# A change to a kernel

A Trainium2 kernel in raw Bass. Each change is traced through the code before it is run; then its result is given, and at the end why.

## The inputs

The reference program's inputs, by name, type and shape:

~~~text
x: float32 [32, 64, 256]
ctx_512: float32 [32, 1601, 64]
L0_xattn_Wq: float32 [256, 256]
L0_xattn_Wkv_expand: float32 [512, 64]
L0_xattn_Wout: float32 [256, 256]
L0_attn_Wq: float32 [256, 2048]
L0_attn_Wk: float32 [256, 512]
L0_attn_Wv: float32 [256, 512]
L0_attn_Wo: float32 [2048, 256]
L0_ffn_norm_w: float32 [256]
L0_ffn_w_gv: float32 [2048, 256]
L0_ffn_w_out: float32 [256, 1024]
~~~

## The kernel

This version passes the check below. Parts that the changes do not touch are left out, as marked.

~~~python
from contextlib import ExitStack
import numpy as np
import concourse.bass as bass
from concourse import mybir
F32 = mybir.dt.float32
F32R = mybir.dt.float32r
BF16 = mybir.dt.bfloat16
ALU = mybir.AluOpType
ACT = mybir.ActivationFunctionType
AX = mybir.AxisListType
ADD_ALL = bass.bass_isa.ReduceOp.add
P = 128
BATCH, SQ, D = 32, 64, 256
L = 64
ROWS = BATCH * SQ
TILES = ROWS // P
CT = 4
CHUNKS = TILES // CT
CR = CT * P
CB = CR // SQ
KD = D // P
XH, XD = 16, 16
# ... lines 23 to 25 left out
AH, AG, AD = 16, 4, 128
PAIRS = AH // 2
GH = AH // AG
FH = 4 * D
FK = FH // P
# ... lines 31 to 42 stand in the diff
    with es:
        def sb(name, shape, dt=F32):
            return es.enter_context(nc.sbuf_tensor(name, shape, dt))
        def sem(name):
            return es.enter_context(nc.semaphore(name))
        xres = sb("xres", [P, TILES, D])
        ident = sb("ident", [P, P])
# ... lines 50 to 55 left out
        round_bias = sb("round_bias", [P, 1])
        unround_bias = sb("unround_bias", [P, 1])
# ... lines 58 to 60 left out
        mv = sb("mv", [P, TILES, 2])
        veps = sb("veps", [P, 4, TILES])
        rstd = sb("rstd", [P, 4, TILES])
        hn = sb("hn", [P, CT, D])
# ... lines 65 to 73 left out
        wgv = sb("wgv", [P, KD, 2 * FH], BF16)
        wdown = sb("wdown", [P, FK, D], BF16)
        sc_sb = sb("sc_sb", [P, 2, 1024])
# ... lines 77 to 82 left out
        wscale = sb("wscale", [P, 2])
        winv = sb("winv", [P, 2])
        with ExitStack() as p1:
            def sb1(name, shape, dt=F32):
                return p1.enter_context(nc.sbuf_tensor(name, shape, dt))
# ... lines 88 to 94 left out
            xwout = sb1("xwout", [P, KD, D])
            vbd = sb1("vbd", [P, CB, OCT, 2, XV])
            on_sb = sb1("on_sb", [P, 2, D])
            xoT = sb1("xoT", [P, KD, P])
        with ExitStack() as p2:
            def sb2(name, shape, dt=F32):
                return p2.enter_context(nc.sbuf_tensor(name, shape, dt))
            kT = sb2("kT", [P, AG, CR])
            v_sb = sb2("v_sb", [P, CT, AG * AD])
# ... lines 104 to 111 stand in the diff
            silu = sb3("silu", [P, 2, HALF])
            hid = sb3("hid", [P, 2, FH])
            hidr = sb3("hidr", [P, 2, FH])
            hidT = sb3("hidT", [P, 2, FH], BF16)
        psum = es.enter_context(nc.psum_tensor("psum", [P, 8, 512], F32))
# ... lines 117 to 125 left out
        s_pieceused = sem("piece_used")
# ... lines 127 to 140 left out
        s_rstd = sem("rstd_ready")
# ... lines 142 to 182 left out
        p2_pe = sem("p2_probsT_in_sbuf")
# ... lines 184 to 188 left out
        p2_yt = sem("p2_y_ready")
        p2_x = sem("p2_residual_updated")
# ... lines 191 to 196 stand in the diff
        p3_qe = sem("p3_rowsT_in_sbuf")
        p3_gv = sem("p3_gate_value_ready")
# ... lines 199 to 205 stand in the diff
        p3_o = sem("p3_down_ready")
        p3_r = sem("p3_residual_steps")
        p3_y = sem("p3_output_ready")
        qT1 = qT_sb[:, :].rearrange("p (m r) -> p m r", m=KD)
        qT2 = qT_sb[:, :].rearrange("p (e b q) -> p e b q", e=2, b=CB)
        xwq_raw = pT_sb[:, 0, 0:KD * D].rearrange("p (k n) -> p k n", k=KD)
# ... lines 212 to 218 stand in the diff
            return psum[:, i:i + n, :].rearrange("p b n -> p (b n)")
        def f32(ap):
            return ap.bitcast(F32)
        w_slices = [wgv[:, 0, :].bitcast(F32)[:, 0:2 * PIECE],
                    wdown[:, :, :].rearrange("p k n -> p (k n)").bitcast(F32)[:, 0:PIECE]]
        x_d = x.rearrange("(t p) c -> p t c", p=P)
        out_d = out.rearrange("(t p) c -> p t c", p=P)
        def has(c, o):
            return not isinstance(c, int) or 0 <= c * CT + o < TILES
# ... lines 228 to 231 left out
        def o_rows(t, g, s, e):
            rows = t[:, g % 2, :, :].rearrange("p h (s t e q) -> p s e t h q", s=2, t=2, e=2)
            return rows[:, s, e, :, :, :]
        def projected(c, i, first):
            if i < 4 and first:
                return [], []
# ... lines 238 to 248 stand in the diff
        fo_flat = f_woutT.rearrange("(p k) n -> p (k n)", p=P)
        wq_d, wk_d, wv_d, wo_d, gv_d, fo_d = (k_on_p(w) for w in (a_wq, a_wk, a_wv, a_wo, f_wgvT, f_woutT))
        def cols(dram, sbuf_list, k, n0):
            return dram[:, k, n0:n0 + PIECE], [t[:, k, n0:n0 + PIECE] for t in sbuf_list]
        att_pieces = [cols(wq_d, (wq_hi, wq_lo), k, n) for k in range(KD) for n in range(0, AH * AD, PIECE)]
# ... lines 254 to 262 left out
        N_ATT, N_MLP = len(att_pieces), len(mlp_pieces)
        CHUNK_PIECES = N_ATT // CHUNKS
        def transpose(dst, src, idn):
            return nc.tensor.matmul(dst, src, idn, start=True, stop=True, is_transpose=True)
        block = es.enter_context(nc.Block())
        @block.sync
        def _(sp):
# ... lines 270 to 272 left out
            def load_piece(i):
                if i >= 2:
                    sp.wait_ge(s_pieceused, i - 1)
# ... lines 276 to 279 left out
            def spread_k(c, half):
                bs = slice(half * CB // 2, (half + 1) * CB // 2)
                for h in range(OCT):
                    rows = slice(h * XD, (h + 1) * XD)
                    sp.dma_start(kbd[rows, bs, :, h % HQ, :], kraw[rows, bs, :, :]).then_inc(p1_kbd[half], 16)
# ... lines 285 to 316 left out
        def _(pool):
            nc.gpsimd.memset(kbd[:, 0:CB // 2, :, :, :], 0.0).then_inc(s_kzero[0], 1)
            pool.wait_ge(s_power, 1)
            def inv_root(use, c, ready, n_uses=1):
                pool.wait_ge(s_mv, ready)
                sl = slice(c * CT, (c + 1) * CT)
                nc.gpsimd.tensor_tensor(rstd[:, use:use + n_uses, sl], veps[:, use:use + n_uses, sl],
                                        power[:, 0:n_uses * CT].rearrange("p (u t) -> p u t", u=n_uses),
                                        ALU.pow).then_inc(s_rstd, 1)
            def split(i):
                hi, lo = att_pieces[i][1]
                pool.wait_ge(s_piece[i % 2], 16 * (i // 2 + 1))
                nc.gpsimd.tensor_scalar(hi, stage[:, i % 2, :], 1.0, None, ALU.mult).then_inc(s_psplit, 1)
                pool.wait_ge(s_psplit, i + 1)
                nc.gpsimd.tensor_tensor(lo, stage[:, i % 2, :], f32(hi), ALU.subtract).then_inc(s_pieceused, 1)
# ... lines 332 to 344 left out
            pool.wait_ge(p1_s, TILES)
            inv_root(1, CHUNKS - 1, 2 * CHUNKS)
            pool.wait_ge(s_scale, 1)
            for i, (src, (dst,), which) in enumerate(mlp_pieces):
                n, b = N_ATT + i, (N_ATT + i) % 2
                pool.wait_ge(s_piece[b], 16 * (n // 2 + 1))
                st = stage[:, b, :]
                nc.gpsimd.tensor_scalar(st, st, winv[:, which:which + 1], 1.0,
                                        ALU.mult, ALU.min).then_inc(s_pq, 1)
                pool.wait_ge(s_pq, 2 * i + 1)
# ... lines 355 to 369 stand in the diff
                pool.wait_ge(p3_r, 2 * t + 1)
                nc.gpsimd.tensor_tensor(xres[:, t, :], xres[:, t, :], ln_sb[:, i, :],
                                        ALU.add).then_inc(p3_r, 1)
        @block.scalar
        def _(act):
            def load_ctx(c):
                for r in range(2):
                    act.dma_start(ctx_c[r * L:(r + 1) * L, :], ctxT[:, bass.ds(c * CR, CR)]).then_inc(s_ctx, 16)
# ... lines 378 to 380 left out
            act.dma_start(ident[:, :], c_ident).then_inc(s_ident, 16)
# ... lines 382 to 391 left out
            def k_front(c, banks=2):
                act.wait_ge(p1_k, c + 1)
                nc.scalar.copy(kraw[:, :, :, :].rearrange("p b m k -> p m b k"),
                               bank(banks, 2).rearrange("p (m b k) -> p m b k", m=KD, b=CB)).then_inc(p1_ke, 1)
            def v_front(c, banks=2):
# ... lines 397 to 401 left out
                for e in range(2):
                    rows = slice(e * SQ, (e + 1) * SQ)
# ... lines 404 to 422 left out
            def phase_1(c, more):
                for j in range(CT):
# ... lines 425 to 445 left out
                    if j == 0:
                        if has(c, -1):
                            act.wait_ge(s_abs, c * 2)
                        for w, flat in zip(w_slices, (gv_flat, fo_flat)):
                            n = w.shape[1]
                            act.dma_start(w, flat[:, bass.ds(c * n, n)]).then_inc(s_fpiece, 16)
                    if j == 2:
                        act.wait_ge(s_fpiece, c * 32 + 32)
                        for i, w in enumerate(w_slices):
                            nc.scalar.activation(w, w, ACT.Abs,
                                                 accum_out=wabs[:, i, bass.ds(c, 1)]).then_inc(s_abs, 1)
# ... lines 457 to 467 left out
            def v_front(c, j):
                act.wait_ge(p2_v, c * CT + j + 1)
                nc.scalar.copy(v_sb[:, j, :], bank(j % 2)).then_inc(p2_ve, 1)
            def evacuate_o(c, g, s, e):
                act.wait_ge(p2_o, (c * AG + g) * 2 + s + 1)
                nc.scalar.copy(o_rows(oT_hi, g, s, e),
                               bank(4 + e).rearrange("p (t h q) -> p t h q", t=2, h=GH)).then_inc(p2_oh, 1)
# ... lines 475 to 534 stand in the diff
                        evacuate_o(b, g, s, 0)
                        evacuate_o(b, g, s, 1)
                    act.wait_ge(p2_sh, c * PAIRS + i + 1)
# ... lines 538 to 543 stand in the diff
                                   ).then_inc(p2_pe, 1)
                    if i < 2:
                        v_front(c, 2 * i)
                        v_front(c, 2 * i + 1)
                    if i == PAIRS - 2 and more:
                        h_front_2(c + 1)
            phase_2(0, True, True)
# ... lines 551 to 567 stand in the diff
            nc.vector.memset(unround_bias[:, :], -ROUND)
            nc.vector.memset(power[:, :], -0.5).then_inc(s_power, 1)
# ... lines 570 to 573 left out
            def chunk_stats(use, first, n):
                for j in range(CT):
                    nc.vector.bn_stats(bn[:, j, :], xres[:, first + j, :]).then_inc(s_stat, 1)
# ... lines 577 to 586 left out
                nc.vector.tensor_scalar(mv[:, bass.ds(first, CT), :], mv_c[:, :, :],
                                        1.0, None, ALU.mult).then_inc(s_mv, 1)
            def normalise(use, it, done):
                for j in range(CT):
                    nc.vector.tensor_scalar(hn[:, j, :], xres[:, it * CT + j, :],
                                            mv[:, it * CT + j, 0:1], rstd[:, use, bass.ds(it * CT + j, 1)],
                                            ALU.subtract, ALU.mult).then_inc(done, 1)
            def per_head(ap, n):
                return ap.unsqueeze(2).to_broadcast([P, ap.shape[1], n])
            def low_half(hi_ready, lo_ready, banks, c):
                dve.wait_ge(hi_ready, c + 1)
                nc.vector.tensor_tensor(hT_lo[:, :, :].rearrange("p k r -> p (k r)"), bank(banks, 2),
                                        f32(hT_hi[:, :, :]).rearrange("p k r -> p (k r)"),
                                        ALU.subtract).then_inc(lo_ready, 1)
# ... lines 601 to 668 left out
            nc.vector.tensor_tensor(xwq_lo[:, :, :], xwq_raw, f32(xwq_hi[:, :, :]),
                                    ALU.subtract).then_inc(s_set_dve, 1)
# ... lines 671 to 688 left out
            def o_low(c, g, s, e):
                dve.wait_ge(p2_oh, (c * AG + g) * CT + 2 * s + e + 1)
                nc.vector.tensor_tensor(o_rows(oT_lo, g, s, e),
                                        bank(4 + e).rearrange("p (t h q) -> p t h q", t=2, h=GH),
                                        f32(o_rows(oT_hi, g, s, e)), ALU.subtract).then_inc(p2_ol, 1)
            def weight_scales():
                dve.wait_ge(s_tot, 1)
                nc.vector.tensor_reduce(wmean[:, :], wtot[:, :, :], AX.X, ALU.add).then_inc(s_set_dve, 1)
                dve.wait_ge(s_set_dve, 4)
                for i, n in enumerate((2 * FH * D, FH * D)):
                    last = nc.vector.tensor_scalar(wscale[:, i:i + 1], wmean[:, i:i + 1], 1.0 / n, 1e-5,
                                                   ALU.mult, ALU.max)
# ... lines 701 to 784 stand in the diff
                for i in range(PAIRS):
                    n = c * PAIRS + i
# ... lines 787 to 790 left out
                    nc.vector.tensor_reduce(small[:, 4, 0:CB], ps, AX.X, ALU.max).then_inc(p2_mx, 1)
                    dve.wait_ge(p2_mx, n + 1)
                    nc.vector.tensor_tensor(sc, ps, per_head(small[:, 4, 0:CB], SQ),
                                            ALU.subtract).then_inc(p2_sh, 1)
# ... lines 795 to 803 left out
                    nc.vector.tensor_reduce(small[:, 5, 0:CB], sc, AX.X, ALU.add).then_inc(p2_rs, 1)
                    dve.wait_ge(p2_rs, 2 * n + 1)
                    nc.vector.reciprocal(small[:, 6, 0:CB], small[:, 5, 0:CB]).then_inc(p2_rs, 1)
                    dve.wait_ge(p2_rs, 2 * n + 2)
                    nc.vector.tensor_tensor(sc, sc, per_head(small[:, 6, 0:CB], SQ),
                                            ALU.mult).then_inc(p2_p, 1)
# ... lines 810 to 819 left out
                    if i < PAIRS - 1 and not (first and i < 2):
# ... lines 821 to 823 left out
                    elif i == PAIRS - 1 and more:
# ... lines 825 to 830 stand in the diff
                        weight_scales()
                    if more and i == PAIRS - 3:
# ... lines 833 to 840 stand in the diff
                        evacuate_k(c + 1, 2)
# ... lines 842 to 859 stand in the diff
                nc.tensor.matmul(dst, w_hi, m_hi, start=k == 0, stop=False)
                nc.tensor.matmul(dst, w_lo, m_hi, start=False, stop=False)
                return nc.tensor.matmul(dst, w_hi, m_lo, start=False, stop=k == nk - 1)
            def transpose_rows(c, banks, normalised, done):
                for j in range(CT):
                    pe.wait_ge(normalised, c * CT + j + 1)
                    for k in range(KD):
                        last = transpose(psum[:, banks + k, j * P:(j + 1) * P], hn[:, j, k * P:(k + 1) * P],
                                         ident[:, :])
                last.then_inc(done, 1)
            def k_front(c, banks=2):
                pe.wait_ge(s_ctx, (c + 1) * 16 * 2)
                for m in range(KD):
                    rows = slice(m * L, (m + 1) * L)
# ... lines 874 to 876 left out
            def v_front(c, banks=2):
                w_par = xwv[:, :].rearrange("p (g e v) -> p e g v", e=2, v=XD)
                for q in range(CB // 2):
                    for r in range(2):
                        b, rows = r * (CB // 2) + q, slice(r * L, (r + 1) * L)
# ... lines 882 to 955 left out
            def project_q(c, h):
# ... lines 957 to 964 left out
                hs = slice(h * AD, (h + 1) * AD)
# ... lines 966 to 969 left out
            def phase_1(c, more):
                for j in range(CT):
# ... lines 972 to 978 left out
                    for r in range(2):
                        rows = slice(r * SQ, (r + 1) * SQ)
# ... lines 981 to 983 left out
                    for m in range(KD):
                        for r in range(2):
                            rows = slice(r * SQ, (r + 1) * SQ)
# ... lines 987 to 1041 left out
            def weight_v(c, g, s):
                pe.wait_ge(p2_pe, c * PAIRS + 2 * g + 2)
# ... lines 1044 to 1047 left out
                for t in (2 * s, 2 * s + 1):
                    for e in range(2):
                        rows = slice(e * SQ, (e + 1) * SQ)
# ... lines 1051 to 1054 left out
            def project_o(c, h):
                g = h // GH
                pe.wait_ge(p2_ol, (c * AG + g) * CT + CT)
                for m in range(KD):
                    ms = slice(m * P, (m + 1) * P)
                    last = three_passes(bank(6 + m), wo_hi[:, h, ms], wo_lo[:, h, ms],
# ... lines 1061 to 1127 stand in the diff
                    early, late = projected(c, i, first)
                    if first and i == 4:
                        pe.wait_ge(s_pieceused, N_ATT)
                    for b, g, s in attended(c, i, first):
                        weight_v(b, g, s)
                    pe.wait_ge(p2_qe, c * AH + 2 * i + 2)
                    for b in range(CB):
                        for e in range(2):
                            last = nc.tensor.matmul(
                                psum[e * SQ:(e + 1) * SQ, 3, b * SQ:(b + 1) * SQ],
# ... lines 1138 to 1141 left out
                        project(CHUNKS - 1, CT - 1)
                    if i == 4 and not first:
# ... lines 1144 to 1149 stand in the diff
                        project_q(c, 2 * i + 2)
                    turned = first and i == 3
                    if first and i == 3:
                        k_front_2(c, 3)
                    if i == PAIRS - 1 and more:
                        k_front_2(c + 1, 1)
                    elif i < PAIRS - 1 and not turned:
# ... lines 1157 to 1161 left out
                    if i == 0 and first:
                        v_front_2(c, 1)
# ... lines 1164 to 1172 stand in the diff
                                         ident[:, :])
                    last.then_inc(p2_pT, 1)
# ... lines 1175 to 1190 left out
                    if i == PAIRS - 2 and more:
                        pe.wait_ge(p2_qe, c * AH + AH)
                        transpose_rows(c + 1, 0, p2_hn, p2_hT)
            phase_2(0, True, True)
            for it in range(1, CHUNKS - 1):
                phase_2(it, False, True)
            phase_2(CHUNKS - 1, False, False)
            c, g, h = CHUNKS - 1, AG - 1, GH * (AG - 2)
# ... lines 1199 to 1215 stand in the diff
    causal = np.where(keys[None, :] <= (parts % SQ)[:, None], 0.0, -(2.0 - 2.0 ** -7) * 2.0 ** 127).astype(f32)
    inv = (f32(1.0) / f32(10000.0) ** (np.arange(0, AD, 2, dtype=f32) / f32(AD))).astype(f32)
# ... lines 1218 to 1249 left out
~~~

## The check

Each version is built for the chip and then run in the instruction-level simulator with its race detector on. The run must end, and the outputs must be finite and agree with the reference within bounds. A version can fail by a data race, a semaphore race, a deadlock, NaN or inf, wrong values, a read of memory that it has not written, or a refusal by the build. The simulator fills memory that was never written with NaN and refuses most reads of bytes that still belong to an earlier tile. The race detector takes semaphore waits and drains, with what follows from them, as order. Queue order serves between TensorE's matmuls and transposes, except in the row-tile case below; on another engine it does not order a compute instruction's write after an earlier compute instruction's read, whatever the distance. It also counts as data races, when nothing orders them, two engines on one PSUM bank and 32-partition quadrant, reads included; two matmuls from different row tiles of one tiling mode into one bank and quadrant; and two Pool instructions in which different Q7 cores both read or both write the same 16 partitions, the cores being counted from each operand's start partition. A wait on an engine's compute instruction covers its earlier compute instructions. Most reads of SBUF or PSUM bytes last written under another tensor's name are refused, padding included.

## Change 1, to the kernel above

~~~diff
--- before.py
+++ after.py
@@ -31,12 +31,13 @@
 HALF = FH // 2
 EPS = 1e-5
 QB = 127.0
-H0_MAX, H1_MAX, STEP, INV, WORTH = 0, 1, 2, 4, 6
+STEP, INV, WORTH = 0, 1, 2
 ROUND = 1.5 * 2.0 ** 23
 PIECE = 512
 U = 4
-AHEAD = 3
-FACTORS = 3
+UNITS = TILES // 2
+LATE = 3 * CT // 2 - 2
+SLOTS = 3 * CT
 def build(nc, x, ctxT, x_wqT, x_wkT, x_wvT, x_woutT, a_wq, a_wk, a_wv, a_wo, f_norm, f_wgvT, f_woutT,
           c_ident, c_causal, c_cosq, c_cosk, out):
     es = ExitStack()
@@ -104,8 +105,9 @@
             oT_hi = sb2("oT_hi", [P, 2, GH, CR], F32R)
             oT_lo = sb2("oT_lo", [P, 2, GH, CR], F32R)
             norm_w = sb2("norm_w", [P, D])
-            uT_sb = sb2("uT_sb", [P, 2, D], BF16)
-            rowf = sb2("rowf", [P, U, 8])
+            uT_sb = sb2("uT_sb", [P, SLOTS, D], BF16)
+            rowx = sb2("rowx", [P, 3, TILES])
+            rowf = sb2("rowf", [P, U, 4])
         with ExitStack() as p3:
             def sb3(name, shape, dt=F32):
                 return p3.enter_context(nc.sbuf_tensor(name, shape, dt))
@@ -191,6 +193,7 @@
         p3_n = sem("p3_rows_centred")
         p3_u = sem("p3_rows_weighted")
         p3_um = sem("p3_rows_max_ready")
+        p3_rf = sem("p3_row_factor_steps")
         p3_f = sem("p3_factor_steps")
         p3_t = sem("p3_rows_rounded")
         p3_qT = sem("p3_rows_transposed")
@@ -199,7 +202,6 @@
         p3_sg = sem("p3_silu_ready")
         p3_h = sem("p3_hidden_ready")
         p3_hm = sem("p3_hidden_max_ready")
-        p3_mm = sem("p3_hidden_max_joined")
         p3_t2 = sem("p3_hidden_rounded")
         p3_hT = sem("p3_hidden_transposed")
         p3_he = sem("p3_hiddenT_in_sbuf")
@@ -212,7 +214,7 @@
         s2_sb = sc_sb[:, 0, CR:2 * CR]
         yT_sb = sc_sb[:, 1, :].rearrange("p (c r) -> p c r", c=KD)
         pT2 = pT_sb[:, :, :].rearrange("p g (t n) -> p g t n", t=CT)
-        u_sb = hn
+        u_sb = sc_sb[:, 0, 0:2 * D].rearrange("p (i d) -> p i d", i=2)
         ur_sb = stage[:, 0, :].rearrange("p (i d) -> p i d", i=2)
         ln_sb = stage[:, 1, :].rearrange("p (i d) -> p i d", i=2)
         def bank(i, n=1):
@@ -238,11 +240,14 @@
             b, g = (c - 1, AG - 2 + i // 2) if i < 4 else (c, i // 2 - 2)
             h = GH * g + 2 * (i % 2)
             return ([(b, h), (b, h + 1)], []) if i == 3 else ([(b, h)], [(b, h + 1)])
-        def steps(c):
-            peeled = isinstance(c, int)
-            return range(-AHEAD - 1 if peeled and c == 0 else 0, CT + 2 if peeled and c == CHUNKS - 1 else CT)
-        def rows_bank(c, o):
-            return 6 if has(c, o - 1) else 3
+        def centred_at(d):
+            return 3 * (d - LATE) - 2
+        def rounded_at(d):
+            return 3 * (d - LATE)
+        def turned_at(d):
+            return max(2, 3 * (d - LATE) + 1)
+        def unit_banks(d):
+            return 2 if d < LATE else 6
         def k_on_p(w):
             return w.rearrange("(k p) n -> p k n", p=P)
         gv_flat = f_wgvT.rearrange("(p k) n -> p (k n)", p=P)
@@ -355,15 +360,13 @@
                 nc.gpsimd.tensor_scalar(st, st, -1.0, ROUND, ALU.max, ALU.add).then_inc(s_pq, 1)
                 pool.wait_ge(s_pq, 2 * i + 2)
                 nc.gpsimd.tensor_scalar(dst, st, -ROUND, None, ALU.add).then_inc(s_pieceused, 1)
-            for c in range(CHUNKS - 1):
-                inv_root(2, c, 2 * CHUNKS + c + 1, n_uses=2)
             pool.wait_ge(s_norm, 16)
             for t in range(TILES):
                 i = t % 2
-                if t == AHEAD + 2:
-                    inv_root(2, CHUNKS - 1, 3 * CHUNKS, n_uses=2)
+                if t % CT == 0:
+                    inv_root(2, t // CT, 2 * CHUNKS + t // CT + 1, n_uses=2)
                 pool.wait_ge(p3_n, t + 1)
-                nc.gpsimd.tensor_tensor(u_sb[:, t % U, :], u_sb[:, t % U, :], norm_w[:, :],
+                nc.gpsimd.tensor_tensor(u_sb[:, i, :], u_sb[:, i, :], norm_w[:, :],
                                         ALU.mult).then_inc(p3_u, 1)
                 nc.gpsimd.tensor_scalar(ln_sb[:, i, :], xres[:, t, :], mv[:, t, 0:1], rstd[:, 2, t:t + 1],
                                         ALU.subtract, ALU.mult).then_inc(p3_r, 1)
@@ -475,60 +478,58 @@
             def evacuate_yT(c):
                 act.wait_ge(p2_y, c + 1)
                 nc.scalar.copy(yT_sb[:, :, :], bank(6, 2)).then_inc(p2_ye, 1)
-            def phase_3(c, part):
-                def round_rows(o):
-                    t = c * CT + o
-                    act.wait_ge(p3_f, FACTORS * t + 2)
-                    if has(c, o - 2):
-                        act.wait_ge(p3_qT, t - 1)
-                    nc.scalar.activation(ur_sb[:, o % 2, :], u_sb[:, o % U, :], ACT.Identity,
-                                         bias=round_bias[:, 0:1],
-                                         scale=rowf[:, (o - AHEAD) % U, INV:INV + 1]).then_inc(p3_t, 1)
-                def evacuate_rowsT(o):
-                    t = c * CT + o
-                    act.wait_ge(p3_qT, t + 1)
-                    if has(c, o - 2):
-                        act.wait_ge(p3_gv, 2 * t - 2)
-                    nc.scalar.activation(uT_sb[:, o % 2, :], psum[:, rows_bank(c, o), 0:D], ACT.Identity,
-                                         bias=unround_bias[:, 0:1]).then_inc(p3_qe, 1)
-                def gate(o, h):
-                    t = c * CT + o
-                    act.wait_ge(p3_gv, 2 * t + h + 1)
-                    if h == 0:
-                        act.wait_ge(p3_f, FACTORS * t + 3)
-                    if has(c, o - 1):
-                        act.wait_ge(p3_h, 2 * t + h - 1)
-                    nc.scalar.activation(silu[:, h, :], bank(2 * h), ACT.Silu,
-                                         scale=rowf[:, (o - AHEAD) % U, WORTH:WORTH + 1]).then_inc(p3_sg, 1)
-                def round_hidden(o):
-                    t = c * CT + o
-                    act.wait_ge(p3_f, FACTORS * (t + AHEAD) + 2)
-                    if has(c, o - 2):
-                        act.wait_ge(p3_hT, t - 1)
-                    i = o % 2
-                    nc.scalar.activation(hidr[:, i, :], hid[:, i, :], ACT.Identity,
-                                         bias=round_bias[:, 0:1],
-                                         scale=rowf[:, o % U, INV + 1:INV + 2]).then_inc(p3_t2, 1)
-                def evacuate_hiddenT(o):
-                    t = c * CT + o
-                    act.wait_ge(p3_hT, t + 1)
-                    if has(c, o - 2):
-                        act.wait_ge(p3_o, t - 1)
-                    nc.scalar.activation(hidT[:, o % 2, :], bank(4, 2), ACT.Identity,
-                                         bias=unround_bias[:, 0:1]).then_inc(p3_he, 1)
+            def round_unit(d):
+                act.wait_ge(p3_rf, 3 * d + 2)
+                if d == 0:
+                    act.wait_ge(s_pieceused, N_ATT + N_MLP)
+                else:
+                    act.wait_ge(p3_qT, d)
+                for i in range(2):
+                    t = 2 * d + i
+                    nc.scalar.activation(ur_sb[:, i, :], u_sb[:, i, :], ACT.Identity, bias=round_bias[:, 0:1],
+                                         scale=rowx[:, INV, t:t + 1]).then_inc(p3_t, 1)
+            def evacuate_unit(d):
+                act.wait_ge(p3_qT, d + 1)
+                t = 2 * d % SLOTS
+                if 2 * d >= SLOTS:
+                    act.wait_ge(p3_gv, 2 * (t + 2))
+                nc.scalar.activation(uT_sb[:, t:t + 2, :], bank(unit_banks(d)), ACT.Identity,
+                                     bias=unround_bias[:, 0:1]).then_inc(p3_qe, 1)
+            def gate(t, h):
+                act.wait_ge(p3_gv, 2 * t + h + 1)
+                if t >= 1:
+                    act.wait_ge(p3_h, 2 * t + h - 1)
+                nc.scalar.activation(silu[:, h, :], bank(2 * h), ACT.Silu,
+                                     scale=rowx[:, WORTH, t:t + 1]).then_inc(p3_sg, 1)
+            def round_hidden(t):
+                act.wait_ge(p3_f, 3 * t + 2)
+                if t >= 2:
+                    act.wait_ge(p3_hT, t - 1)
+                nc.scalar.activation(hidr[:, t % 2, :], hid[:, t % 2, :], ACT.Identity,
+                                     bias=round_bias[:, 0:1],
+                                     scale=rowf[:, t % U, INV:INV + 1]).then_inc(p3_t2, 1)
+            def evacuate_hiddenT(t):
+                act.wait_ge(p3_hT, t + 1)
+                if t >= 2:
+                    act.wait_ge(p3_o, t - 1)
+                nc.scalar.activation(hidT[:, t % 2, :], bank(4, 2), ACT.Identity,
+                                     bias=unround_bias[:, 0:1]).then_inc(p3_he, 1)
+            def phase_3(part):
                 for j in part:
-                    if has(c, j + 1):
-                        evacuate_rowsT(j + 1)
-                    if has(c, j - 1):
+                    if j >= 1:
                         round_hidden(j - 1)
-                    if has(c, j + 2):
-                        round_rows(j + 2)
-                    if has(c, j + 1):
+                    if j + 1 < TILES:
                         gate(j + 1, 0)
-                    if has(c, j - 1):
+                    if j >= 1:
                         evacuate_hiddenT(j - 1)
-                    if has(c, j + 1):
+                    if j + 1 < TILES:
                         gate(j + 1, 1)
+                    for d in range(LATE, UNITS):
+                        if j == turned_at(d):
+                            evacuate_unit(d)
+                    for d in range(LATE + 1, UNITS):
+                        if j == rounded_at(d):
+                            round_unit(d)
             def phase_2(c, first, more):
                 for i in range(PAIRS):
                     for b, g, s in attended(c, i, first):
@@ -538,6 +539,14 @@
                     nc.scalar.activation(s2_sb, s2_sb, ACT.Exp).then_inc(p2_e, 1)
                     if i == 3 and not first:
                         evacuate_yT(c - 1)
+                    if i == PAIRS - 1 and not first:
+                        round_unit(2 * c - 2)
+                    if i == 0 and c >= 2:
+                        evacuate_unit(2 * c - 4)
+                    if i == 1 and c >= 2:
+                        round_unit(2 * c - 3)
+                    if i == 2 and c >= 2:
+                        evacuate_unit(2 * c - 3)
                     act.wait_ge(p2_pT, c * PAIRS + i + 1)
                     nc.scalar.copy(pT2[:, i // 2 % 2, :, (i % 2) * P:(i % 2 + 1) * P],
                                    bank(2).rearrange("p (t n) -> p t n", t=CT)
@@ -551,17 +560,16 @@
             for it in range(1, CHUNKS - 1):
                 phase_2(it, False, True)
             phase_2(CHUNKS - 1, False, False)
-            nc.scalar.preload_act_table(ACT.Silu)
-            act.wait_ge(s_pieceused, N_ATT + N_MLP)
-            phase_3(0, [-2])
             for j in range(CT):
                 evacuate_o(CHUNKS - 1, AG - 1, j // 2, j % 2)
-            phase_3(0, [-1])
+            nc.scalar.preload_act_table(ACT.Silu)
+            phase_3([-1, 0])
+            round_hidden(0)
             evacuate_yT(CHUNKS - 1)
-            phase_3(0, range(0, CT))
-            for it in range(1, CHUNKS - 1):
-                phase_3(it, steps(it))
-            phase_3(CHUNKS - 1, steps(CHUNKS - 1))
+            gate(2, 0)
+            evacuate_hiddenT(0)
+            gate(2, 1)
+            phase_3(range(2, TILES + 1))
         @block.vector
         def _(dve):
             nc.vector.memset(round_bias[:, :], ROUND)
@@ -701,84 +709,80 @@
                 last.then_inc(s_set_dve, 1)
                 dve.wait_ge(s_set_dve, 5)
                 nc.vector.reciprocal(winv[:, :], wscale[:, :]).then_inc(s_scale, 1)
-            def update_residual(c, y_banks=6):
+            def update_residual(c):
                 dve.wait_ge(p2_yt, c + 1)
                 for j in range(CT):
                     n = c * CT + j
                     nc.vector.tensor_tensor(xres[:, n, :], xres[:, n, :],
-                                            psum[:, y_banks + j // 2, (j % 2) * D:(j % 2 + 1) * D],
+                                            psum[:, 6 + j // 2, (j % 2) * D:(j % 2 + 1) * D],
                                             ALU.add).then_inc(p2_x, 1)
+            def mlp_stats(c):
                 dve.wait_ge(p2_x, c * CT + CT)
                 nc.vector.memset(carrier[:, 2:3], 0.0)
                 chunk_stats(2, c * CT, c + 2 * CHUNKS)
-            def phase_3(c, part):
-                def centre_rows(o):
-                    t = c * CT + o
-                    dve.wait_ge(s_rstd, c + o // CT + 2 * CHUNKS + 1)
-                    if has(c, o - U):
-                        dve.wait_ge(p3_t, t - U + 1)
-                    nc.vector.tensor_scalar(u_sb[:, o % U, :], xres[:, t, :], mv[:, t, 0:1],
-                                            rstd[:, 3, bass.ds(t, 1)], ALU.subtract,
+            def centre_unit(d):
+                dve.wait_ge(s_rstd, d * 2 // CT + 2 * CHUNKS + 1)
+                if d >= 1:
+                    dve.wait_ge(p3_t, 2 * d)
+                for i in range(2):
+                    t = 2 * d + i
+                    nc.vector.tensor_scalar(u_sb[:, i, :], xres[:, t, :], mv[:, t, 0:1],
+                                            rstd[:, 3, t:t + 1], ALU.subtract,
                                             ALU.mult).then_inc(p3_n, 1)
-                def rows_max(o):
-                    t = c * CT + o
-                    dve.wait_ge(p3_u, t + 1)
-                    nc.vector.tensor_reduce(rowf[:, (o - AHEAD) % U, STEP:STEP + 1], u_sb[:, o % U, :],
+            def unit_factors(d):
+                two = slice(2 * d, 2 * d + 2)
+                for i in range(2):
+                    dve.wait_ge(p3_u, 2 * d + i + 1)
+                    nc.vector.tensor_reduce(rowx[:, STEP, 2 * d + i:2 * d + i + 1], u_sb[:, i, :],
                                             AX.X, ALU.max, apply_absolute_value=True).then_inc(p3_um, 1)
-                def hidden(o, h):
-                    t = c * CT + o
-                    dve.wait_ge(p3_sg, 2 * t + h + 1)
-                    if h == 0:
-                        dve.wait_ge(p3_f, FACTORS * t + 3)
-                    hs = slice(h * HALF, (h + 1) * HALF)
-                    nc.vector.scalar_tensor_tensor(hid[:, o % 2, hs], bank(2 * h + 1),
-                                                   rowf[:, (o - AHEAD) % U, WORTH:WORTH + 1],
-                                                   silu[:, h, :], ALU.mult, ALU.mult).then_inc(p3_h, 1)
-                def hidden_max(o, h):
-                    t = c * CT + o
-                    dve.wait_ge(p3_h, 2 * t + h + 1)
-                    nc.vector.tensor_reduce(rowf[:, o % U, H0_MAX + h:H0_MAX + h + 1],
-                                            hid[:, o % 2, h * HALF:(h + 1) * HALF],
-                                            AX.X, ALU.max, apply_absolute_value=True).then_inc(p3_hm, 1)
-                def finish(o):
-                    t = c * CT + o
-                    dve.wait_ge(p3_o, t + 1)
-                    dve.wait_ge(p3_r, 2 * t + 2)
-                    nc.vector.scalar_tensor_tensor(xres[:, t, :], psum[:, 7, 0:D],
-                                                   rowf[:, o % U, WORTH + 1:WORTH + 2],
-                                                   xres[:, t, :], ALU.mult, ALU.add).then_inc(p3_y, 1)
+                dve.wait_ge(p3_um, 2 * d + 2)
+                nc.vector.tensor_scalar(rowx[:, STEP, two], rowx[:, STEP, two], 1e-5, 1.0 / QB,
+                                        ALU.max, ALU.mult).then_inc(p3_rf, 1)
+                dve.wait_ge(p3_rf, 3 * d + 1)
+                nc.vector.reciprocal(rowx[:, INV, two], rowx[:, STEP, two]).then_inc(p3_rf, 1)
+                nc.vector.tensor_scalar(rowx[:, WORTH, two], rowx[:, STEP, two], wscale[:, 0:1], None,
+                                        ALU.mult).then_inc(p3_rf, 1)
+            def hidden(t, h):
+                dve.wait_ge(p3_sg, 2 * t + h + 1)
+                if t >= 2:
+                    dve.wait_ge(p3_t2, t - 1)
+                hs = slice(h * HALF, (h + 1) * HALF)
+                nc.vector.scalar_tensor_tensor(hid[:, t % 2, hs], bank(2 * h + 1), rowx[:, WORTH, t:t + 1],
+                                               silu[:, h, :], ALU.mult, ALU.mult).then_inc(p3_h, 1)
+            def hidden_max(t):
+                dve.wait_ge(p3_h, 2 * t + 2)
+                nc.vector.tensor_reduce(rowf[:, t % U, STEP:STEP + 1], hid[:, t % 2, :],
+                                        AX.X, ALU.max, apply_absolute_value=True).then_inc(p3_hm, 1)
+            def hidden_factors(t):
+                f = rowf[:, t % U, :]
+                dve.wait_ge(p3_hm, t + 1)
+                nc.vector.tensor_scalar(f[:, STEP:STEP + 1], f[:, STEP:STEP + 1], 1e-5, 1.0 / QB,
+                                        ALU.max, ALU.mult).then_inc(p3_f, 1)
+                dve.wait_ge(p3_f, 3 * t + 1)
+                nc.vector.reciprocal(f[:, INV:INV + 1], f[:, STEP:STEP + 1]).then_inc(p3_f, 1)
+                nc.vector.tensor_scalar(f[:, WORTH:WORTH + 1], f[:, STEP:STEP + 1], wscale[:, 1:2], None,
+                                        ALU.mult).then_inc(p3_f, 1)
+            def finish(t):
+                dve.wait_ge(p3_o, t + 1)
+                dve.wait_ge(p3_r, 2 * t + 2)
+                dve.wait_ge(p3_f, 3 * t + 3)
+                nc.vector.scalar_tensor_tensor(xres[:, t, :], psum[:, 7, 0:D], rowf[:, t % U, WORTH:WORTH + 1],
+                                               xres[:, t, :], ALU.mult, ALU.add).then_inc(p3_y, 1)
+            def phase_3(part):
                 for j in part:
-                    n, f = c * CT + j, rowf[:, j % U, :]
-                    rows, hid_rows = has(c, j + AHEAD), has(c, j)
-                    if hid_rows:
+                    if j < TILES:
                         hidden(j, 0)
-                    if rows:
-                        rows_max(j + AHEAD)
-                    if hid_rows:
                         hidden(j, 1)
-                        hidden_max(j, 0)
-                        hidden_max(j, 1)
-                    if has(c, j - 2):
+                        hidden_max(j)
+                    if j >= 2:
                         finish(j - 2)
-                    if hid_rows:
-                        dve.wait_ge(p3_hm, 2 * n + 2)
-                        nc.vector.tensor_tensor(f[:, STEP + 1:STEP + 2], f[:, H0_MAX:H0_MAX + 1],
-                                                f[:, H1_MAX:H1_MAX + 1], ALU.max).then_inc(p3_mm, 1)
-                    if has(c, j + AHEAD + 1):
-                        centre_rows(j + AHEAD + 1)
-                    if not (rows or hid_rows):
-                        continue
-                    a, b = (0 if rows else 1), (2 if hid_rows else 1)
-                    if rows:
-                        dve.wait_ge(p3_um, n + AHEAD + 1)
-                    if hid_rows:
-                        dve.wait_ge(p3_mm, n + 1)
-                    nc.vector.tensor_scalar(f[:, STEP + a:STEP + b], f[:, STEP + a:STEP + b], 1e-5, 1.0 / QB,
-                                            ALU.max, ALU.mult).then_inc(p3_f, 1)
-                    dve.wait_ge(p3_f, FACTORS * (n + AHEAD) + 1)
-                    nc.vector.reciprocal(f[:, INV + a:INV + b], f[:, STEP + a:STEP + b]).then_inc(p3_f, 1)
-                    nc.vector.tensor_tensor(f[:, WORTH + a:WORTH + b], f[:, STEP + a:STEP + b],
-                                            wscale[:, a:b], ALU.mult).then_inc(p3_f, 1)
+                    if j < TILES:
+                        hidden_factors(j)
+                    for d in range(LATE + 2, UNITS):
+                        if j == centred_at(d):
+                            centre_unit(d)
+                        if j == centred_at(d) + 1:
+                            unit_factors(d)
             def phase_2(c, first, more):
                 sc = s2_sb.rearrange("p (b k) -> p b k", b=CB)
                 ps = bank(3).rearrange("p (b k) -> p b k", b=CB)
@@ -825,6 +829,10 @@
                         evacuate_k(c + 1, 1)
                     if i == 3 and not first:
                         update_residual(c - 1)
+                    if i == 4 and not first:
+                        mlp_stats(c - 1)
+                    if i == 0 and c >= 2:
+                        unit_factors(2 * c - 3)
                     if first and i == 0:
                         new_rows_stats(CHUNKS - 1, 2 * CHUNKS - 1)
                     if first and i == 3:
@@ -833,8 +841,10 @@
                         if first:
                             dve.wait_ge(s_rstd, 2 * CHUNKS)
                         normalise(1, c + 1, p2_hn)
-                    if not more and i >= PAIRS - AHEAD - 1:
-                        phase_3(0, [i - PAIRS])
+                    if i == PAIRS - 3 and not first:
+                        centre_unit(2 * c - 2)
+                    if i == PAIRS - 2 and not first:
+                        unit_factors(2 * c - 2)
                     if more and i == PAIRS - 2:
                         low_half(p2_hi, p2_lo, 0, c + 1)
                     if more and i == PAIRS - 1:
@@ -842,18 +852,20 @@
                         evacuate_k(c + 1, 3)
                         evacuate_q(c + 1, 0)
                         evacuate_q(c + 1, 1)
+                    if i == PAIRS - 1 and not first:
+                        centre_unit(2 * c - 1)
             phase_2(0, True, True)
             for it in range(1, CHUNKS - 1):
                 phase_2(it, False, True)
             phase_2(CHUNKS - 1, False, False)
             for j in range(CT):
                 o_low(CHUNKS - 1, AG - 1, j // 2, j % 2)
-            phase_3(0, [0])
-            update_residual(CHUNKS - 1, y_banks=4)
-            phase_3(0, range(1, CT))
-            for it in range(1, CHUNKS - 1):
-                phase_3(it, steps(it))
-            phase_3(CHUNKS - 1, steps(CHUNKS - 1))
+            phase_3([0])
+            unit_factors(LATE + 1)
+            phase_3([1])
+            update_residual(CHUNKS - 1)
+            mlp_stats(CHUNKS - 1)
+            phase_3(range(2, TILES + 2))
         @block.tensor
         def _(pe):
             def three_passes(dst, w_hi, w_lo, m_hi, m_lo, k, nk=KD):
@@ -1061,67 +1073,67 @@
                                         oT_hi[:, g % 2, h % GH, :], oT_lo[:, g % 2, h % GH, :], h, AH)
                 if h == AH - 1:
                     last.then_inc(p2_y, 1)
-            def transpose_y(c, y_banks=6):
+            def transpose_y(c):
                 pe.wait_ge(p2_ye, c + 1)
                 for j in range(CT):
                     for m in range(KD):
-                        last = transpose(psum[:, y_banks + j // 2, (j % 2) * D + m * P:(j % 2) * D + (m + 1) * P],
+                        last = transpose(psum[:, 6 + j // 2, (j % 2) * D + m * P:(j % 2) * D + (m + 1) * P],
                                          yT_sb[:, m, j * P:(j + 1) * P], ident[:, :])
                 last.then_inc(p2_yt, 1)
-            def phase_3(c, part):
-                def transpose_rounded_rows(o):
-                    t = c * CT + o
-                    pe.wait_ge(p3_t, t + 1)
-                    if has(c, o - 1):
-                        pe.wait_ge(p3_qe, t)
+            def turn_unit(d):
+                pe.wait_ge(p3_t, 2 * d + 2)
+                if d > LATE:
+                    pe.wait_ge(p3_qe, d)
+                elif d < LATE:
+                    pe.wait_ge(p2_pe, (d // 2 + 2) * PAIRS + 2 * (d % 2))
+                for i in range(2):
                     for k in range(KD):
-                        last = transpose(psum[:, rows_bank(c, o), k * P:(k + 1) * P],
-                                         ur_sb[:, o % 2, k * P:(k + 1) * P], ident[:, :])
-                    last.then_inc(p3_qT, 1)
-                def gate_value(o, h):
-                    t = c * CT + o
-                    if h == 0:
-                        pe.wait_ge(p3_qe, t + 1)
-                    if has(c, o - 1):
-                        pe.wait_ge(p3_h, 2 * t + h - 1)
-                    for b, c0 in ((2 * h, FH), (2 * h + 1, 0)):
-                        c0 += h * HALF
-                        for k in range(KD):
-                            last = nc.tensor.matmul(bank(b), uT_sb[:, o % 2, k * P:(k + 1) * P],
-                                                    wgv[:, k, c0:c0 + HALF],
-                                                    start=k == 0, stop=k == KD - 1)
-                    last.then_inc(p3_gv, 1)
-                def transpose_hidden(o):
-                    t = c * CT + o
-                    pe.wait_ge(p3_t2, t + 1)
-                    if has(c, o - 1):
-                        pe.wait_ge(p3_he, t)
-                    else:
-                        pe.wait_ge(p2_x, TILES)
-                    for k in range(FK):
-                        last = transpose(psum[:, 4 + k // 4, (k % 4) * P:(k % 4 + 1) * P],
-                                         hidr[:, o % 2, k * P:(k + 1) * P], ident[:, :])
-                    last.then_inc(p3_hT, 1)
-                def down(o):
-                    t = c * CT + o
-                    pe.wait_ge(p3_he, t + 1)
-                    if has(c, o - 1):
-                        pe.wait_ge(p3_y, t)
-                    for k in range(FK):
-                        last = nc.tensor.matmul(psum[:, 7, 0:D], hidT[:, o % 2, k * P:(k + 1) * P],
-                                                wdown[:, k, :], start=k == 0, stop=k == FK - 1)
-                    last.then_inc(p3_o, 1)
+                        last = transpose(psum[:, unit_banks(d), i * D + k * P:i * D + (k + 1) * P],
+                                         ur_sb[:, i, k * P:(k + 1) * P], ident[:, :])
+                last.then_inc(p3_qT, 1)
+            def gate_value(t, h):
+                if h == 0:
+                    pe.wait_ge(p3_qe, t // 2 + 1)
+                if t >= 1:
+                    pe.wait_ge(p3_h, 2 * t + h - 1)
+                for b, c0 in ((2 * h, FH), (2 * h + 1, 0)):
+                    c0 += h * HALF
+                    for k in range(KD):
+                        last = nc.tensor.matmul(bank(b), uT_sb[:, t % SLOTS, k * P:(k + 1) * P],
+                                                wgv[:, k, c0:c0 + HALF],
+                                                start=k == 0, stop=k == KD - 1)
+                last.then_inc(p3_gv, 1)
+            def transpose_hidden(t):
+                pe.wait_ge(p3_t2, t + 1)
+                if t >= 1:
+                    pe.wait_ge(p3_he, t)
+                for k in range(FK):
+                    last = transpose(psum[:, 4 + k // 4, (k % 4) * P:(k % 4 + 1) * P],
+                                     hidr[:, t % 2, k * P:(k + 1) * P], ident[:, :])
+                last.then_inc(p3_hT, 1)
+            def down(t):
+                pe.wait_ge(p3_he, t + 1)
+                if t >= 1:
+                    pe.wait_ge(p3_y, t)
+                else:
+                    pe.wait_ge(p2_x, TILES)
+                for k in range(FK):
+                    last = nc.tensor.matmul(psum[:, 7, 0:D], hidT[:, t % 2, k * P:(k + 1) * P],
+                                            wdown[:, k, :], start=k == 0, stop=k == FK - 1)
+                last.then_inc(p3_o, 1)
+            def phase_3(part):
                 for j in part:
-                    if has(c, j + 1):
-                        transpose_rounded_rows(j + 1)
-                    if has(c, j - 2):
+                    if j >= 2:
                         down(j - 2)
-                    if has(c, j + 1):
+                    if j + 1 < TILES:
                         gate_value(j + 1, 0)
-                    if has(c, j - 1):
+                    if 1 <= j <= TILES:
                         transpose_hidden(j - 1)
-                    if has(c, j + 1):
+                    if j + 1 < TILES:
                         gate_value(j + 1, 1)
+                    for d in range(LATE, UNITS):
+                        if j == turned_at(d):
+                            turn_unit(d)
             def phase_2(c, first, more):
                 for i in range(PAIRS):
                     n = c * PAIRS + i
@@ -1144,6 +1156,10 @@
                         pe.wait_ge(p2_x, c * CT)
                     for b, h in early:
                         project_o(b, h)
+                    if i == 0 and c >= 2:
+                        turn_unit(2 * c - 4)
+                    if i == 2 and c >= 2:
+                        turn_unit(2 * c - 3)
                     if i == PAIRS - 1 and more:
                         k_front_2(c + 1, 0)
                     elif i < PAIRS - 1:
@@ -1164,9 +1180,14 @@
                     if i == PAIRS - 1 and not more:
                         for b, h in late:
                             project_o(b, h)
+                        gate_value(0, 0)
                     pe.wait_ge(p2_p, n + 1)
                     if not (first and i == 0):
                         pe.wait_ge(p2_pe, n)
+                    if i == 0 and c >= 2:
+                        pe.wait_ge(p3_qe, 2 * c - 3)
+                    if i == 2 and c >= 2:
+                        pe.wait_ge(p3_qe, 2 * c - 2)
                     for j in range(CT):
                         last = transpose(psum[:, 2, j * P:(j + 1) * P],
                                          s2_sb[:, j * P:(j + 1) * P],
@@ -1199,17 +1220,21 @@
             project_o(c, h)
             weight_v(c, g, 0)
             project_o(c, h + 1)
+            project_o(c, h + 2)
             weight_v(c, g, 1)
-            for h in range(h + 2, AH):
-                project_o(c, h)
-                if h == AH - GH:
-                    pe.wait_ge(s_pieceused, N_ATT + N_MLP)
-                    phase_3(0, [-1])
-            transpose_y(c, y_banks=4)
-            phase_3(0, range(0, CT))
-            for it in range(1, CHUNKS - 1):
-                phase_3(it, steps(it))
-            phase_3(CHUNKS - 1, steps(CHUNKS - 1))
+            project_o(c, h + 3)
+            gate_value(0, 1)
+            project_o(c, h + 4)
+            gate_value(1, 0)
+            project_o(c, h + 5)
+            gate_value(1, 1)
+            project_o(c, h + 6)
+            project_o(c, h + 7)
+            gate_value(2, 0)
+            transpose_hidden(0)
+            transpose_y(c)
+            gate_value(2, 1)
+            phase_3(range(2, TILES + 2))
 def _constants():
     f32 = np.float32
     keys, parts = np.arange(SQ), np.arange(P)
~~~

### Trace

1. Diff in order.
   - Constants: UNITS=8, LATE=4, SLOTS=12. AHEAD, FACTORS, H0_MAX and H1_MAX go.
   - p2 tensors: `uT_sb` grows to 12 slots, `rowx` is new, `rowf` shrinks to [P,4,4].
   - Semaphores: `p3_rf` added, `p3_mm` removed.
   - `u_sb` moves from `hn` to `sc_sb[:, 0, 0:512]`.
   - Helpers place two-tile units in phase 2 (bank 2) or phase 3 (bank 6).
   - Pool: `inv_root(2, ...)` runs every fourth tile.
   - ACT, DVE, PE: units 0 to 4 (and the centring of 5) run inside phase 2. The tail is reordered; the y transpose goes back to banks 6 and 7; `gate_value(0,0)` moves into the last pair.

2. Unit schedule. `turned_at`: d=4→2, 5→4, 6→7, 7→10. `rounded_at`: 5→3, 6→6, 7→9. `centred_at`: 6→4, 7→7.
   - DVE: c=1 centres 0 (i=5), factors 0 (i=6), centres 1 (i=7). c=2 factors 1 (i=0), centres 2, factors 2, centres 3. c=3 factors 3, centres 4, factors 4, centres 5. The tail does `unit_factors(LATE + 1)`, which is 5.
   - ACT rounds 0 (c=1), 1 and 2 (c=2), 3 and 4 (c=3), then 5 to 7 in phase 3.
   - PE turns 0 and 1 in c=2, 2 and 3 in c=3, 4 to 7 in phase 3.
   Every unit gets each step once, in ascending order, so the counted semaphores line up.

3. Does the first unit hang? `centre_unit(0)` waits `s_rstd` 9, which is Pool's `inv_root(2, 0, 9)` at t=0. That follows the 12 MLP pieces and `s_mv` 9 from `mlp_stats(0)` at c=1, i=4, one pair earlier on DVE. Pool's pieces need `s_scale`, set at c=0. At t=12 `inv_root` needs `s_mv` 12 from `mlp_stats(3)`, while Pool's earlier tiles need only `centre_unit(5)` (c=3, i=7). No cycle appears among printed lines; sync's load order is left out.

4. Is `u_sb` overwritten too early? `centre_unit(1)` waits `p3_t` 2, set by `round_unit(0)` at ACT i=7, which waits `p3_rf` 2 from DVE i=6. That follows both `p3_um` reduces and Pool's `p3_u`, so the chain closes all users. `s2_sb` is columns 512 to 1024 and `yT_sb` is row 1, so neither overlaps columns 0 to 512. Any other phase 2 use of those columns would be in left-out lines.

5. Is bank 2 shared safely? At c=2, i=0, `turn_unit(0)` waits `p2_pe` (0+2)*8=16: all earlier probability copies are read. At i=2, d=1 waits 18. c=3 gives 24 and 26. The following probability transposes wait `p3_qe` 1, 2, 3, 4, so ACT's evacuation is complete. ACT issues `evacuate_unit` before `wait_ge(p2_pT, ...)`, and PE issues the turn before that transpose, so neither waits backwards. Four 128-column fp32 transposes fill exactly 512 columns: one bank.

6. `evacuate_unit` has output [P,2,256] and input [P,512]. Is that refused? The passing line `nc.scalar.copy(yT_sb[:, :, :], bank(6, 2))` already pairs a 3-D output with a 2-D input of equal count on this engine. The new pairing is the same form.

7. The gate lost its wait for WORTH: round waits `p3_rf` 3d+2, while WORTH is increment 3d+3. Can ACT read it early? For units 0 to 4, ACT later waits `p2_sh` of a later DVE pair (unit 4: i=6, then i=7). Unit 5 is factored before DVE's j=1, and `gate(10, 0)` stands after `round_hidden(8)`, which waits `p3_f` 26. Unit 6 is factored at j=5 and gated at j=11; unit 7 at j=8 and gated at j=13. A wait on DVE's later instruction covers the earlier WORTH. DVE's own `hidden` read inherits this through `p3_sg`.

8. p3 lies over p2: `silu` 0–4 KiB and `hid` 4–12 over `kT` (0–8) and `v_sb` (8–16); `hidr` 12–20; `hidT` 20–24, reaching `oT_hi[:, 0]`.
   - `gate(0, 0)` follows `p3_gv` 1, issued after the last score matmuls; the Trainium skill's tensor engine page says MATMULs start and complete in program order, so `kT` is done.
   - `hid[:, 1]` and `hidr[:, 0]` follow gate values issued after `weight_v(c, g, 1)`.
   - `hidr[:, 1]` follows `gate_value(1, ·)`, after `project_o` of head 11, the last reader of group slot 0. `hidT` follows `transpose_hidden(0)`, which PE issues later still.
   Closed by issue order plus the `p3_gv` waits.

9. Tail PSUM. `gate_value(0, 0)` writes banks 0 and 1 after `p2_qe` 64; the projection lines themselves are left out. `gate_value(0, 1)` writes banks 2 and 3 after `p2_pe` 32 (inside `weight_v`) and `p2_p` 32. Hidden transposes take banks 4 and 5 after `p2_ol` complete. `transpose_y` waits `p2_ye` 4. `down(0)` waits `p2_x` 16 before bank 7, and as it precedes `turn_unit(4)`, bank 6 is free too. The skill's PSUM page wants guards by bank and quadrant; each reuse has one.

10. Tail deadlock. ACT runs gates 0 and 1, `round_hidden(0)`, `evacuate_yT(3)`, `gate(2,0)`, `evacuate_hiddenT(0)`, `gate(2,1)`. PE gives `gate_value(1,1)`, heads 14 and 15 (`p2_y`), `gate_value(2,0)` needing `p3_h` 3 from `hidden(1,0)`, `transpose_hidden(0)`, `transpose_y`, `gate_value(2,1)`. DVE runs hidden 0, `unit_factors(5)`, hidden 1, then `update_residual(3)`. Each wait points backwards. At the end PE and DVE reach j=17 for tile 15; ACT reaches j=16.

11. Slot reuse. `uT_sb` unit 6 goes to slots 0 and 1 after `p3_gv` 4; unit 7 to 2 and 3 after 8; both match the last readers, `gate_value(1,1)` and `(3,1)`. `rowf` slot t%4: DVE's `finish(t-4)` read needs more than queue order, and gets it: `gate_value(t, ·)` follows `down(t-3)`, which waits `p3_y` t-3, and `hidden(t)` follows that via `p3_sg`. `hid` reuse waits `p3_t2` t-1, correct for tile t-2.

12. The removed PE wait on `s_pieceused`: `round_unit(0)` makes that wait on ACT, and `p3_qe` carries it to `gate_value`, so `wgv` and `wdown` are written. `ur_sb` in `stage` is covered by the same wait. Growth is about 5.2 KiB per partition inside p2, which shares space with p1; the total cannot be formed.

13. Forecast: no printed line gives a fault. The riskiest new access is the unguarded WORTH read in `gate`, closed by ACT's later waits on `p2_sh` and `p3_f`. Remaining doubt sits in left-out users of `sc_sb[:, 0, 0:512]` and in space. A pass is expected.

Verdict before the run: it passes the check (chance of passing: 77 in 100).

### Result

The version passed the check. It also gave the right result on a Trainium2 chip.

## Why change 1 passed

A near version failed with a data race:

~~~text
PsumBankConflict: PSUM bank conflict (core 0): PE WRITE(psum) and the earlier DVE READ(psum) both use PSUM bank 7, partitions 0-31, and nothing orders them: the earlier instruction is DVE instruction #642 and engine PE is only synchronized with DVE instructions through #635.
Prior Instruction I-2356 : DVE TensorTensor out=[dt.float32@xres_set+3584:[[4096, 128], [1, 256]]] in=[dt.float32@xres_set+3584:[[4096, 128], [1, 256]], dt.float32@psum_set+3584:[[4096, 128], [1, 256]]] op=AluOpType.add  update:S[p2_residual_updated]++1
[cut]
~~~

From that version to this one:

~~~diff
--- before.py
+++ after.py
@@ -242,9 +242,9 @@
             return ([(b, h), (b, h + 1)], []) if i == 3 else ([(b, h)], [(b, h + 1)])
         def centred_at(d):
-            return 2 * (d - LATE) - 2
+            return 3 * (d - LATE) - 2
         def rounded_at(d):
-            return centred_at(d) + 1
+            return 3 * (d - LATE)
         def turned_at(d):
-            return 2 if d == LATE else centred_at(d) + 3
+            return max(2, 3 * (d - LATE) + 1)
         def unit_banks(d):
             return 2 if d < LATE else 6
@@ -570,5 +570,4 @@
             evacuate_hiddenT(0)
             gate(2, 1)
-            round_unit(LATE + 1)
             phase_3(range(2, TILES + 1))
         @block.vector
@@ -1084,9 +1083,7 @@
             def turn_unit(d):
                 pe.wait_ge(p3_t, 2 * d + 2)
-                if d == LATE:
-                    pe.wait_ge(p2_x, TILES)
-                elif d > LATE:
+                if d > LATE:
                     pe.wait_ge(p3_qe, d)
-                else:
+                elif d < LATE:
                     pe.wait_ge(p2_pe, (d // 2 + 2) * PAIRS + 2 * (d % 2))
                 for i in range(2):
@@ -1119,4 +1116,6 @@
                 if t >= 1:
                     pe.wait_ge(p3_y, t)
+                else:
+                    pe.wait_ge(p2_x, TILES)
                 for k in range(FK):
                     last = nc.tensor.matmul(psum[:, 7, 0:D], hidT[:, t % 2, k * P:(k + 1) * P],
~~~

The place that could most easily break is PSUM bank 7 where phase 2 hands over to phase 3. `update_residual(CHUNKS - 1)` reads banks 6 and 7 on DVE, and `down(0)` then writes `psum[:, 7, 0:D]` on PE. In `phase_3` at j=2, PE issues `down(0)` first; `turn_unit(4)` comes at the end of the same trip.

The near version had `pe.wait_ge(p2_x, TILES)` only in `turn_unit`, for `d == LATE`, so it stood after `down(0)`. Its message names a DVE add on `xres_set+3584`, which is tile 14 (3584/256), reading `psum_set+3584`, the start of bank 7, and updating `p2_residual_updated`. That is the j=2 step of the last chunk's update. The PE instruction is not named; it is likely the first matmul of `down(0)`.

Here the `else` branch of `down` waits for `p2_x` 16 before that write. `turn_unit(4)`, the first user of bank 6 afterwards, follows it on PE and is covered too.

The deciding rule, that two engines on one bank and quadrant need an order, reads included, comes from the check and the message. The Trainium skill's PSUM page agrees and makes it a hardware error. The near version on a chip: not run.

The trace in hindsight. The forecast was right. Step 9 decided it: "`down(0)` waits `p2_x` 16 before bank 7, and as it precedes `turn_unit(4)`, bank 6 is free too" is exactly the protection the near version lacked.

Step 1 is false in "ACT, DVE, PE: units 0 to 4 (and the centring of 5) run inside phase 2": PE turns and ACT evacuates only units 0 to 3 there, and unit 4 is turned and evacuated in phase 3 at j=2. Step 2 has PE's part right.

Step 13 ranked the WORTH read as riskiest; the near run points to bank 7 instead. Steps 3, 4, 9 and 12 left load order, other users of `sc_sb[:, 0, 0:512]`, the projection lines and the space total to left-out lines. The pass settles these for the check.

To carry over. When work is reordered around a PSUM bank handed from one phase to the next, find the first write to each bank in the engine's issue order and check that the wait for the old reader stands before it, not in a later helper.
